# A change to a kernel

A Trainium2 kernel in raw Bass. Each change is traced through the code before it is run; then its result is given, and at the end why.

## The inputs

From the reference program:

~~~python
kernel_name = 'mk_cond_seq_d4_seqx_r8_fd9f0c'
~~~

The reference program's inputs, by name, type and shape:

~~~text
x: float32 [32, 32, 128]
condB_theta: float32 [32]
condB_phi: float32 [32]
itok_B_34_63: int32 [32]
fside_Bx16xSxS_0: float32 [32, 16, 32, 32]
itok_B_0_15: int32 [32]
condB_gatescore: float32 [32]
mask_Bx1xSxS_bk0: bool [32, 1, 32, 32]
L1_cond_W_ada: float32 [128, 256]
L1_cond_b_ada: float32 [256]
L1_cond_Wq: float32 [128, 128]
L1_cond_bq: float32 [128]
L1_cond_Wk: float32 [128, 128]
L1_cond_bk: float32 [128]
L1_cond_Wv: float32 [128, 128]
L1_cond_bv: float32 [128]
L1_cond_Wo: float32 [128, 128]
L1_cond_bo: float32 [128]
L1_cond_W1: float32 [128, 512]
L1_cond_b1: float32 [512]
L1_cond_W2: float32 [512, 128]
L1_cond_b2: float32 [128]
L1_cond_g2: float32 [128]
L1_cond_beta2: float32 [128]
L2_cond_down_W: float32 [32, 128]
L2_cond_down_b: float32 [32]
L2_cond_up_W: float32 [128, 32]
L2_cond_up_b: float32 [128]
L2_cond_expert_W: float32 [16, 32, 32]
L2_cond_expert_b: float32 [16, 32]
L2_cond_domain_emb: float32 [16, 32]
L2_cond_ln_gamma: float32 [128]
L2_cond_ln_beta: float32 [128]
L3_cond_Wq: float32 [128, 128]
L3_cond_bq: float32 [128]
L3_cond_Wk: float32 [128, 128]
L3_cond_bk: float32 [128]
L3_cond_Wv: float32 [128, 128]
L3_cond_bv: float32 [128]
L3_cond_Wo: float32 [128, 128]
L3_cond_bo: float32 [128]
L3_cond_W1: float32 [128, 512]
L3_cond_b1: float32 [512]
L3_cond_W2: float32 [512, 128]
L3_cond_b2: float32 [128]
L3_cond_gamma1: float32 [128]
L3_cond_beta1: float32 [128]
L3_cond_gamma2: float32 [128]
L3_cond_beta2: float32 [128]
~~~

## The kernel

This version passes the check below. Parts that the changes do not touch are left out, as marked.

~~~python
from contextlib import ExitStack
import numpy as np
import concourse.bass as bass
from concourse import mybir
F32 = mybir.dt.float32
BF16 = mybir.dt.bfloat16
I32 = mybir.dt.int32
U8 = mybir.dt.uint8
ALU = mybir.AluOpType
ACT = mybir.ActivationFunctionType
AX = mybir.AxisListType
B, S, D, F, H = 32, 32, 128, 512, 16
DH = D // H
P = 128
CHUNKS = 4
HB = B // CHUNKS
TOK = HB * S
TILES = TOK // P
TB = P // S
# ... lines 20 to 26 stand in the diff
MAGIC = 12582912.0
TWO_PI_HI = 6.28125
# ... lines 29 to 35 stand in the diff
        row_sums10 context10 attn_out10 transposes_mid10 ffn_in_010 ffn_in_110 ffn_in_210 ffn_in_310
        ffn_out_a10 ffn_out_b10 ffn_out_c10 adapter_transposes20 bv_out30 adapter_down20 adapter_expert20
        adapter_up20 transposes_in30 project_k30 project_q30 scores30 project_v30 row_sums30 context30
        attn_out30 transposes_mid30 ffn_in_030 ffn_in_130 ffn_in_230 ffn_in_330 ffn_out_a30 ffn_out_b30
# ... lines 40 to 52 left out
        project_v33 row_sums33 context33 attn_out33 transposes_mid33 ffn_in_033 ffn_in_133 ffn_in_233
        ffn_in_333 ffn_out_a33 ffn_out_b33 ffn_out_c33""",
    "DVE": """
        rotate_sines10 rotate10 ada_scale00 ada_rows00 small_operands00 one_hot_domains00 out_bias10
# ... lines 57 to 83 stand in the diff
        adapter_residual20 adapter_rstd20 rstd_in30 residual_in30 rstd_mid30 residual_mid30 gate_residual30
        rotate_sines11 rotate11 clear_v11 scale_mask11 rstd_in11 residual_in11 subtract_b11 rstd_mid11
        residual_mid11 adapter_residual21 adapter_rstd21 rstd_in31 residual_in31 rstd_mid31 residual_mid31
        gate_residual31 rotate_sines12 rotate12 clear_v12 scale_mask12 rstd_in12 residual_in12 subtract_b12
        rstd_mid12 residual_mid12 adapter_residual22 adapter_rstd22 rstd_in32 residual_in32 rstd_mid32
# ... lines 89 to 93 left out
for _name, _width in [("bq1", 1), ("bk1", 1), ("bv1", 1), ("g1", 1), ("beta1", 1), ("b11", FC),
                      ("bq3", 1), ("bk3", 1), ("bv3", 1), ("gin3", 1), ("bin3", 1), ("g3", 1),
                      ("beta3", 1), ("b13", FC), ("down_b", 1), ("down_wT", A)]:
    _at = sum(w for _, w in COLS.values())
    COLS[_name] = (_at, _width)
NCOLS = sum(w for _, w in COLS.values())
ROWS = ["ada_scale", "ada_shift", "bo1", "b21", "up_b", "ln_g", "ln_b", "bo3", "b23"]
CONSTS = {}
for _name, _width in [("ident", P), ("kspread", J), ("ones_diag", 32), ("causal", S),
                      ("freq", 1), ("turns", 1), ("phase", 1), ("to_tokens", P), ("expert_no", 1),
                      ("row_e", 1)]:
    _at = sum(w for _, w in CONSTS.values())
    CONSTS[_name] = (_at, _width)
NCONSTS = sum(w for _, w in CONSTS.values())
# ... lines 108 to 128 left out
def cond_seq(nc, x, fside, mask, cols, rows, consts, w_ada, w1, w3, experts, up_wT, scalars, steps,
             domains, out):
    with ExitStack() as ctx:
        def sb(name, shape, dt=F32):
            return ctx.enter_context(nc.sbuf_tensor(name, shape, dt))
        def sem(name):
            return ctx.enter_context(nc.semaphore(name))
        cols_sb = sb("cols_sb", [P, NCOLS])
        rows_sb = sb("rows_sb", [P, len(ROWS), D])
        const_sb = sb("const_sb", [P, NCONSTS])
        wada_sb = sb("wada_sb", [P, 2 * D])
        w_sb = {1: sb("w1_sb", [P, 5 * D + 2 * F]), 3: sb("w3_sb", [P, 5 * D + 2 * F])}
# ... lines 141 to 146 left out
        def col(name):
            at, width = COLS[name]
            return cols_sb[:, at:at + width]
        def row(name):
            return rows_sb[:, ROWS.index(name), :]
        def const(name, rows_=P):
            at, width = CONSTS[name]
            return const_sb[0:rows_, at:at + width]
        ident = const("ident")
        wq, wk, wv, wo, wf1, wf2, wo_turned = ({} for _ in range(7))
        for layer in (1, 3):
            w = w_sb[layer]
# ... lines 159 to 162 left out
        angle = sb("angle", [TB, B // TB, 8])
        turn = sb("turn", [TB, B // TB, 8])
        rot4 = sb("rot4", [TB, B // TB, 9])
        rot = sb("rot", [P, B // TB, 9])
        emb_e = sb("emb_e", [P, B])
        emb_t = sb("emb_t", [P, B])
        emb = sb("emb", [P, P])
        ada_seq = sb("ada_seq", [P, 2 * D])
        of_token = sb("of_token", [P, B, S])
        hot = sb("hot", [E + 1, 6, B])
        wselT = sb("wselT", [A, B, A])
# ... lines 174 to 180 stand in the diff
        def each(name, shape, dt=F32):
            return [sb(f"{name}_{c}", shape, dt) for c in range(CHUNKS)]
        xin = each("xin", [P, TILES, D])
        xrot = each("xrot", [P, TILES, D])
# ... lines 185 to 192 left out
        mv = each("mv", [P, TILES, 2])
        rstd = each("rstd", [P, TILES])
        feat = each("feat", [P, TOK])
        qT = each("qT", [P, TOK])
        ks = each("ks", [P, J, HB, S])
        vs = each("vs", [P, HB, J, 32])
        bias = sb("bias", [P, B, J, S])
        sc = each("sc", [P, HB, J, S])
        peak = each("peak", [P, HB, J])
        pt = each("pt", [P, HB, J, S])
        rsum = each("rsum", [P, TOK])
        ctxT = each("ctxT", [P, TOK])
        act = [k[:, :, :, :].rearrange("p j b s -> p (j b s)").rearrange("p (c n) -> p c n", c=FC) for k in ks]
        hid = [t[0:A, :] for t in ctxT]
        hid2 = [t[0:A, :] for t in rsum]
        ps = [ctx.enter_context(nc.psum_tensor(f"ps_{c}", [P, 4 * TOK], F32)) for c in range(CHUNKS)]
        def slot(c, i, width=TOK):
            return ps[c][:, i * TOK:i * TOK + width]
        def slot_tiles(c, i):
            return slot(c, i).rearrange("p (t n) -> p t n", t=TILES)
        (consts_in, cols_in, ada_rows_in, rows_in, wada_in, small_in, steps_in, up_in, expert_in,
         mask_in, out_done) = (
# ... lines 215 to 226 stand in the diff
            return [sem(f"{name}_{c}") for c in range(CHUNKS)]
        (mask_scaled, ada_made, modulated, transposed, feat_ready, stats_done, scale_made, normed, projected,
         k_spread, q_copied, v_spread, softmax_steps, subtracted, exped, prob_T, ctx_made,
         recip_made, ctx_ready, tokens_made, mid_ready, res_b_ready, mid_b_ready, ffn1_made, ffn_act, post_ready,
         adapter_made, down_act, adapter_steps) = (
            per_chunk(n) for n in ("mask_scaled", "ada_made", "modulated", "transposed", "feat_ready", "stats_done",
                                   "scale_made", "normed", "projected", "k_spread", "q_copied", "v_spread",
# ... lines 234 to 237 left out
        def upto(layer, count, each_layer):
            return (layer // 2) * each_layer + count
        TRANSPOSE = {"in1": 1, "mid1": 2, "adapter": 3, "in3": 4, "mid3": 5}
        PRODUCT = {"attn1": 1, "ffn1": 2, "up": 3, "attn3": 4, "ffn3": 5}
# ... lines 242 to 248 stand in the diff
            return ps[c][:, b0 * P:b1 * P].rearrange("p (n s) -> p n s", s=S)
        def peaks(c, b0=0, b1=HB):
            return peak[c][:, b0:b1, :].rearrange("p b j -> p (b j)").unsqueeze(2)\
                .to_broadcast([P, (b1 - b0) * J, S])
        LAST = CHUNKS - 1
        experts_ps, ebias_ps = ps[LAST][0:A, 0:A * B], ps[LAST][A:2 * A, 0:B]
        seq_ps = slot(2, 0)
        rot_ps, bo1_ps, bo3_ps = slot(1, 2, B // TB * 9), slot(1, 3, D), slot(0, 1, D)
        BANK = HB // 2
# ... lines 258 to 263 left out
        def _(sp):
            sp.dma_start(scalar_sb[:, :, :], scalars).then_inc(small_in, 16)
            sp.dma_start(const_sb[:, :], consts).then_inc(consts_in, 16)
            sp.dma_start(steps_sb[:, :], steps.partition_broadcast(P)).then_inc(steps_in, 16)
            sp.dma_start(xin[0][:, :, :], x[:, 0:TILES, :]).then_inc(x_in[0], 16)
# ... lines 269 to 283 stand in the diff
            for c in range(CHUNKS):
                sp.wait_ge(post_ready[c], 2 + TILES)
                dst = out.rearrange("(u b) s d -> (b s) u d", b=TB)[:, c * TILES:(c + 1) * TILES, :]
                sp.dma_start(dst, post[c][:, :, :]).then_inc(out_done, 16)
            sp.wait_ge(out_done, 16 * CHUNKS)
        @block.gpsimd
# ... lines 290 to 297 stand in the diff
            def scale_mask(layer, c):
                b0, b1 = c * HB, (c + 1) * HB
                pool.wait_ge(mask_in, 16 * G)
                pool.tensor_scalar(mask_b[:, b0:b1, :], mask_u8[:, b0:b1, :], MASKED, None,
                                   ALU.mult).then_inc(mask_scaled[c], 1)
            def add_row(dst, src, what):
                return pool.tensor_tensor(dst, src, what.unsqueeze(1).to_broadcast([P, TILES, D]), ALU.add)
# ... lines 305 to 311 left out
            def residual_mid(layer, c):
                pool.wait_ge(mid_ready[c], MIDDLE[f"mid{layer}"])
                pool.wait_ge(rows_in, 16)
                add_row(mid_b[c][:, :, :], mid[c][:, :, :], row(f"b2{layer}")).then_inc(mid_b_ready[c], 1)
            def gate_residual(layer, c):
                t0 = c * TILES
                gate = rot[:, t0:t0 + TILES, 8:9].to_broadcast([P, TILES, D])
                for n, (what, op) in enumerate([(res[c][:, :, :], ALU.subtract), (gate, ALU.mult),
                                                (res[c][:, :, :], ALU.add)]):
                    pool.wait_ge(mid_b_ready[c], upto(3, n + 1, 1))
# ... lines 322 to 329 left out
            def rotate_sines(layer, c):
                pool.wait_ge(x_in[min(c, 1)], 16 if c == 0 else 16 * (CHUNKS - 1))
                pool.wait_ge(rot_set, 1)
                t0 = c * TILES
                x5 = xin[c][:, :, :].rearrange("p t (i a f) -> p t i a f", a=2, f=2)
                sin_part = norm[c][:, :, :].rearrange("p t (i a f) -> p t i a f", a=2, f=2)
                s4 = rot[:, t0:t0 + TILES, 4:8].rearrange("p t (a f) -> p t a f", f=2)
                for i in range(2):
                    pool.tensor_tensor(sin_part[:, :, :, :, i], x5[:, :, :, :, 1 - i],
                                      s4[:, :, :, i].unsqueeze(2).to_broadcast([P, TILES, D // 4, 2]),
                                      ALU.mult).then_inc(modulated[c], 1)
            def rotate(layer, c):
                t0 = c * TILES
                x4 = xin[c][:, :, :].rearrange("p t (i f) -> p t i f", f=4)
                pool.tensor_tensor(xrot[c][:, :, :].rearrange("p t (i f) -> p t i f", f=4), x4,
                                  rot[:, t0:t0 + TILES, 0:4].unsqueeze(2).to_broadcast([P, TILES, D // 4, 4]),
                                  ALU.mult).then_inc(modulated[c], 1)
                pool.wait_ge(modulated[c], 3)
                pool.tensor_tensor(xrot[c][:, :, :], xrot[c][:, :, :], norm[c][:, :, :],
                                  ALU.add).then_inc(modulated[c], 1)
            run_steps("POOL", {
                "rotate_sines": rotate_sines, "rotate": rotate,
                "rstd_in": lambda layer, c: norm_scale(f"in{layer}", c), "clear_v": clear_v, "scale_mask": scale_mask,
                "residual_in": residual_in, "subtract_b": subtract_b,
                "rstd_mid": lambda layer, c: norm_scale(f"mid{layer}", c), "residual_mid": residual_mid,
                "gate_residual": gate_residual, "adapter_residual": adapter_residual,
# ... lines 356 to 376 stand in the diff
                    sca.preload_act_table_set("natural_log_exp_and_others")
                    tables[0] = "log_exp"
            log_exp_tables()
            def take_experts(layer, c):
                sca.wait_ge(sel_made, 1)
                sca.copy(wselT[:, :, :].rearrange("a b o -> a o b"),
                         experts_ps.rearrange("a (o b) -> a o b", b=B)).then_inc(sel_set, 1)
                sca.copy(ebias[:, :], ebias_ps).then_inc(sel_set, 1)
            def features(which, c, at_slot, affine=None):
                sca.wait_ge(transposed[c], TRANSPOSE[which])
                sca.wait_ge(cols_in, 16)
                if affine:
                    ins = sca.activation(feat[c][:, :], slot(c, at_slot), ACT.Identity, scale=col(affine[0]),
                                         bias=col(affine[1]))
                else:
                    ins = sca.activation(feat[c][:, :], slot(c, at_slot), ACT.Copy)
                ins.then_inc(feat_ready[c], 1)
            def features_in(layer, c):
# ... lines 395 to 400 stand in the diff
                sca.activation(qT[c][:, :], slot(c, 0), ACT.Identity, bias=col(f"bq{layer}")).then_inc(q_copied[c], 1)
            def spread_v(layer, c):
                sca.wait_ge(projected[c], upto(layer, 5, 5))
                sca.wait_ge(mask_scaled[c], 1)
                for g in range(G):
                    src = slot(c, 1)[g * 32:(g + 1) * 32, :].rearrange("p (n d) -> p n d", d=DH)
                    dst = vs[c][g * 32:(g + 1) * 32].rearrange("p b j f -> p (b j) f")
                    sca.copy(dst[:, :, g * DH:(g + 1) * DH], src).then_inc(v_spread[c], 1)
            def exps(layer, c):
                log_exp_tables()
                sca.wait_ge(softmax_steps[c], upto(layer, SOFTMAX_STEPS[layer], SOFTMAX_STEPS[1]))
                if layer == 1:
                    sca.wait_ge(subtracted[c], 1)
                sca.activation(rows_of(sc, c), rows_of(sc, c), ACT.Exp).then_inc(exped[c], 1)
            def recip(layer, c):
                log_exp_tables()
                sca.wait_ge(ctx_made[c], upto(layer, 1, 2))
                sca.activation(rsum[c][:, :], slot(c, 2), ACT.Ln).then_inc(recip_made[c], 1)
                sca.wait_ge(recip_made[c], upto(layer, 1, 2))
                sca.activation(rsum[c][:, :], rsum[c][:, :], ACT.Exp, scale=-1.0).then_inc(recip_made[c], 1)
            def gelu(layer, c, i):
                func = ACT.Gelu_apprx_sigmoid if layer == 1 else ACT.Gelu
                tables[0] = "gelu"
                sca.wait_ge(ffn1_made[c], upto(layer, 2 * (i // 2) + 2, FC))
                sca.activation(act[c][:, i, :], slot(c, i), func,
                               bias=col(f"b1{layer}")[:, i:i + 1]).then_inc(ffn_act[c], 1)
            def adapter_gelu(layer, c):
                sca.wait_ge(adapter_made[c], 1)
                tables[0] = "gelu"
                sca.activation(hid[c], slot(c, 0)[0:A, :], ACT.Gelu,
# ... lines 431 to 437 stand in the diff
                "adapter_features": lambda layer, c: features("adapter", c, 3), "adapter_gelu": adapter_gelu})
        @block.tensor
        def _(pe):
            def transpose_tiles(src, c, at_slot, tile_ready=None):
                for t in range(TILES):
                    if tile_ready:
# ... lines 444 to 454 stand in the diff
                      rot4[:, :, :].rearrange("p t c -> p (t c)"), start=True, stop=True).then_inc(rot_spread, 1)
            def choose_experts(layer, c):
                pe.wait_ge(expert_in, 48)
                pe.wait_ge(hot_set, 1)
                for o in range(A):
                    pe.matmul(experts_ps[:, o * B:(o + 1) * B], expert_sb[:, o * A:(o + 1) * A],
                              hot[:, 5, :], start=True, stop=True)
                pe.matmul(ebias_ps, expert_sb[0:E, A * A:A * A + A], hot[0:E, 5, :], start=True,
# ... lines 463 to 474 stand in the diff
                if layer == 1:
                    pe.wait_ge(rot_set, 1)
                else:
                    pe.wait_ge(post_ready[0], 1)
                pe.matmul(bo1_ps if layer == 1 else bo3_ps, col(f"bv{layer}").to_broadcast([P, P]), wo[layer], start=True,
# ... lines 480 to 486 stand in the diff
                    b0 = c * HB + t * TB
                    last = pe.matmul(ps[c][:, t * 2 * D:(t + 1) * 2 * D],
                                     of_token[:, b0:b0 + TB, :].rearrange("p b s -> p (b s)"),
                                     ada_seq[:, :], start=True, stop=True)
                last.then_inc(ada_made[c], 1)
            def transposes_in(layer, c):
                if layer == 1:
                    if c == 1:
                        pe.wait_ge(bo_set, 1)
                    transpose_tiles(res, c, 3, (modulated[c], 4 + TILES + 1))
# ... lines 497 to 507 stand in the diff
                pe.wait_ge(softmax_steps[c], 1 if layer == 1 else upto(3, 3, SOFTMAX_STEPS[1]))
                for b in range(HB):
                    for g in range(G):
                        at = 32 * group_in(g, b // BANK)
                        last = pe.matmul(slot(c, 1)[g * 32:(g + 1) * 32, b * 32:(b + 1) * 32],
                                         feat[c][:, b * S:(b + 1) * S], wv[layer][:, at:at + 32],
                                         start=True, stop=True)
                last.then_inc(projected[c], 1)
            def scores(layer, c):
                pe.wait_ge(small_set, 1)
                pe.wait_ge(k_spread[c], upto(layer, 1, 1))
                pe.wait_ge(q_copied[c], upto(layer, 1, 1))
                if layer == 1:
                    pe.wait_ge(mask_scaled[c], 2)
                for bank in range(2):
                    if layer == 1:
                        b0 = c * HB + bank * BANK
                        masks = mask_b[:, b0:b0 + BANK, :].unsqueeze(2).to_broadcast([P, BANK, J, S])
                    else:
                        masks = causal_b[:, :].unsqueeze(1).to_broadcast([P, BANK * J, S])
                    for quadrant in range(G):
                        g = group_in(quadrant, bank)
                        rows_g, rows_out = slice(g * 32, (g + 1) * 32), slice(quadrant * 32, (quadrant + 1) * 32)
                        pe.matmul(ps[c][rows_out, bank * BANK * P:(bank + 1) * BANK * P], ident_b[rows_g, rows_g],
                                  masks[rows_g], start=True, stop=False)
                for i in range(BANK):
                    for bank in range(2):
                        b = bank * BANK + i
                        for quadrant in range(G):
                            g = group_in(quadrant, bank)
                            rows_g, rows_out = slice(g * 32, (g + 1) * 32), slice(quadrant * 32, (quadrant + 1) * 32)
                            last = pe.matmul(ps[c][rows_out, b * P:(b + 1) * P], qT[c][rows_g, b * S:(b + 1) * S],
                                             ks[c][rows_g, :, b, :], start=False, stop=(i == BANK - 1))
                        if i == BANK - 1:
                            last.then_inc(projected[c], 1)
            def row_sums(layer, c):
                pe.wait_ge(prob_T[c], upto(layer, 1, 1))
                for j in range(J):
                    last = pe.matmul(slot(c, 2)[32 * j:32 * j + 32, :], const("ones_diag"), pt[c][:, :, j, :],
                                     start=True, stop=True)
                last.then_inc(ctx_made[c], 1)
            def context(layer, c):
                pe.wait_ge(v_spread[c], upto(layer, J, J))
                for b in range(HB):
                    for j in range(J):
                        last = pe.matmul(slot(c, 0)[32 * j:32 * j + 32, b * S:(b + 1) * S],
                                         vs[c][:, b, j, :], pt[c][:, b, j, :], start=True, stop=True)
                last.then_inc(ctx_made[c], 1)
            def attn_out(layer, c):
                pe.wait_ge(ctx_ready[c], upto(layer, 1, 1))
                for t in range(TILES):
                    last = pe.matmul(slot(c, 3)[:, t * D:(t + 1) * D], ctxT[c][:, t * P:(t + 1) * P],
                                     (wo, wo_turned)[t * TB // BANK][layer], start=True, stop=True)
                last.then_inc(tokens_made[c], 1)
# ... lines 562 to 567 left out
            def ffn_out(layer, c, parts):
                for t, i in parts:
                    pe.wait_ge(ffn_act[c], upto(layer, max(i + 1, 2), FC))
                    last = pe.matmul(slot(c, 0)[:, t * D:(t + 1) * D], act[c][:, i, t * P:(t + 1) * P],
                                     wf2[layer][:, i, :], start=(i == 0), stop=(i == FC - 1))
                if parts[-1] == (TILES - 1, FC - 1):
                    last.then_inc(tokens_made[c], 1)
# ... lines 575 to 577 left out
            def adapter_down(layer, c):
                pe.wait_ge(feat_ready[c], TRANSPOSE["adapter"])
                pe.matmul(slot(c, 0)[0:A, :], col("down_wT"), feat[c][:, :], start=True, stop=True)\
                    .then_inc(adapter_made[c], 1)
            def adapter_expert(layer, c):
                pe.wait_ge(down_act[c], 1)
                for b in range(HB):
                    last = pe.matmul(slot(c, 2)[0:A, b * S:(b + 1) * S], wselT[:, c * HB + b, :],
                                     hid[c][:, b * S:(b + 1) * S], start=True, stop=True)
                last.then_inc(adapter_made[c], 1)
            def adapter_up(layer, c):
                pe.wait_ge(adapter_steps[c], 1)
                pe.wait_ge(up_in, 16)
                for t in range(TILES):
                    last = pe.matmul(slot(c, 0)[:, t * D:(t + 1) * D], hid2[c][:, t * P:(t + 1) * P], up_sb[:, :],
                                     start=True, stop=True)
                last.then_inc(tokens_made[c], 1)
# ... lines 595 to 607 left out
        def _(dve):
# ... lines 609 to 613 left out
            def reduce_angle(a, t, turns, phase):
                link(dve.tensor_scalar(t, a, 1 / (2 * np.pi), turns, ALU.mult, ALU.add))
                link(dve.tensor_scalar(t, t, MAGIC, None, ALU.add))
                link(dve.tensor_scalar(t, t, -MAGIC, None, ALU.add))
                link(dve.scalar_tensor_tensor(a, t, -TWO_PI_HI, a, ALU.mult, ALU.add))
# ... lines 619 to 625 stand in the diff
                src = scalar_sb[:, which, :]
                for i in (0, 1):
                    dve.tensor_scalar(angle[:, :, 2 * which + i], src, float(np.pi / 2), None, ALU.add)
                dve.tensor_copy(angle[:, :, 4 + 2 * which], src)
                last = dve.tensor_scalar(angle[:, :, 5 + 2 * which], src, -1.0, None, ALU.mult)
            link(last)
            reduce_angle(angle[:, :, :], turn[:, :, :], 0.0, 0.0).then_inc(angles_set, 1)
            dve.wait_ge(consts_in, 16)
            dve.wait_ge(steps_in, 16)
            link(dve.tensor_copy(emb_t[:, :], steps_sb[:, :]))
            link(dve.tensor_scalar(emb_e[:, :], emb_t[:, :], 40.0, const("freq"), ALU.mult, ALU.mult))
            reduce_angle(emb_e[:, :], emb_t[:, :], const("turns"), const("phase")).then_inc(emb_angle, 1)
            dve.wait_ge(rot_spread, 1)
            dve.tensor_copy(rot[:, :, :].rearrange("p t c -> p (t c)"), rot_ps).then_inc(rot_set, 1)
            def one_hot_domains(layer, c):
# ... lines 641 to 643 left out
                dve.tensor_tensor(hot[:, 3, :], hot[:, 0, :], hot[:, 2, :], ALU.is_equal)
                link(dve.tensor_scalar(hot[:, 1, :], hot[:, 2, :], const("expert_no", E + 1), None, ALU.is_equal))
                link(dve.scalar_tensor_tensor(hot[:, 4, :], hot[:, 1, :], const("row_e", E + 1), hot[:, 3, :],
                                              ALU.subtract, ALU.mult))
# ... lines 648 to 653 stand in the diff
                n = NORM[which] * STAT_STEPS
                for t in range(TILES):
                    if tile_ready:
                        dve.wait_ge(tile_ready[0], tile_ready[1] + t)
                    dve.bn_stats(stats[c][:, t, :], src[c][:, t, :]).then_inc(stats_done[c], 1)
# ... lines 659 to 668 stand in the diff
            def rotate_sines(layer, c):
                dve.wait_ge(x_in[min(c, 1)], 16 if c == 0 else 16 * (CHUNKS - 1))
                dve.wait_ge(rot_set, 1)
                t0 = c * TILES
                x5 = xin[c][:, :, :].rearrange("p t (i a f) -> p t i a f", a=2, f=2)
                sin_part = norm[c][:, :, :].rearrange("p t (i a f) -> p t i a f", a=2, f=2)
                s4 = rot[:, t0:t0 + TILES, 4:8].rearrange("p t (a f) -> p t a f", f=2)
                for i in range(2):
                    dve.tensor_tensor(sin_part[:, :, :, :, i], x5[:, :, :, :, 1 - i],
                                      s4[:, :, :, i].unsqueeze(2).to_broadcast([P, TILES, D // 4, 2]),
                                      ALU.mult).then_inc(modulated[c], 1)
            def rotate(layer, c):
                t0 = c * TILES
                x4 = xin[c][:, :, :].rearrange("p t (i f) -> p t i f", f=4)
                dve.tensor_tensor(xrot[c][:, :, :].rearrange("p t (i f) -> p t i f", f=4), x4,
                                  rot[:, t0:t0 + TILES, 0:4].unsqueeze(2).to_broadcast([P, TILES, D // 4, 4]),
                                  ALU.mult).then_inc(modulated[c], 1)
                dve.wait_ge(modulated[c], 3)
                dve.tensor_tensor(xrot[c][:, :, :], xrot[c][:, :, :], norm[c][:, :, :],
                                  ALU.add).then_inc(modulated[c], 1)
            def ada_scale(layer, c):
                dve.wait_ge(ada_rows_in, 16)
                link(dve.tensor_scalar(row("ada_scale"), row("ada_scale"), 1.0, None, ALU.add))
            def ada_rows(layer, c):
                dve.wait_ge(seq_made, 1)
                dve.tensor_tensor(ada_seq[:, :], seq_ps, rows_sb[:, 0:2, :].rearrange("p r n -> p (r n)"),
                                  ALU.add).then_inc(emb_set, 1)
            def stats_in1(layer, c):
                dve.wait_ge(modulated[c], 4)
# ... lines 698 to 704 stand in the diff
                                             ada[:, t, 0, :], ALU.subtract, ALU.mult).then_inc(modulated[c], 1)
                for t in range(TILES):
                    dve.wait_ge(modulated[c], 4 + t + 1)
                    dve.scalar_tensor_tensor(res[c][:, t, :], norm[c][:, t, :], rstd[c][:, t:t + 1],
                                             ada[:, t, 1, :], ALU.mult, ALU.add).then_inc(modulated[c], 1)
            def out_bias(layer, c):
                dve.wait_ge(bo_made, layer // 2 + 1)
                dve.wait_ge(rows_in, 16)
                if layer == 3:
                    dve.wait_ge(adapter_made[0], 2)
                dve.tensor_tensor(bo_all[:, layer // 2, :], bo1_ps if layer == 1 else bo3_ps, row(f"bo{layer}"),
                                  ALU.add).then_inc(bo_set, 1)
            def spread_k(layer, c):
                dve.wait_ge(projected[c], upto(layer, 1, 5))
                dve.wait_ge(cols_in, 16)
                dve.scalar_tensor_tensor(ks[c][:, :, :, :].rearrange("p j b s -> p j (b s)"),
                                         slot(c, 2).unsqueeze(1).to_broadcast([P, J, TOK]), col(f"bk{layer}"),
                                         const("kspread").unsqueeze(2).to_broadcast([P, J, TOK]), ALU.add,
                                         ALU.mult).then_inc(k_spread[c], 1)
            banks = [(0, BANK), (BANK, HB)]
            def add_bias(layer, c):
                dve.wait_ge(bias_in[c], 16)
                for i, (b0, b1) in enumerate(banks):
                    dve.wait_ge(projected[c], 3 + i)
                    dve.tensor_tensor(rows_of(sc, c, b0, b1), score_rows(c, b0, b1),
                                      bias[:, c * HB + b0:c * HB + b1].rearrange("p b j s -> p (b j) s"),
                                      ALU.add).then_inc(softmax_steps[c], 1)
            def peaks_of(layer, c):
                for i, (b0, b1) in enumerate(banks):
                    if layer == 1:
                        dve.wait_ge(softmax_steps[c], i + 1)
                    else:
                        dve.wait_ge(projected[c], upto(3, 3 + i, 5))
# ... lines 738 to 740 left out
            def subtract_a(layer, c):
                bank = banks[0]
                dve.wait_ge(softmax_steps[c], 3 if layer == 1 else upto(3, 1, SOFTMAX_STEPS[1]))
                dve.tensor_tensor(rows_of(sc, c, *bank), rows_of(sc, c, *bank) if layer == 1 else score_rows(c, *bank),
                                  peaks(c, *bank), ALU.subtract).then_inc(softmax_steps[c], 1)
            def subtract_b(layer, c):
                bank = banks[1]
                dve.wait_ge(softmax_steps[c], upto(3, 2, SOFTMAX_STEPS[1]))
                dve.tensor_tensor(rows_of(sc, c, *bank), score_rows(c, *bank), peaks(c, *bank),
                                  ALU.subtract).then_inc(softmax_steps[c], 1)
            def transpose_probs(layer, c):
                dve.wait_ge(exped[c], upto(layer, 1, 1))
                dve.transpose(pt[c][:, :, :, :].rearrange("p b j s -> p (b j s)"),
                              sc[c][:, :, :, :].rearrange("p b j s -> p (b j s)")).then_inc(prob_T[c], 1)
            def normalise(layer, c):
                dve.wait_ge(ctx_made[c], upto(layer, 2, 2))
                dve.wait_ge(recip_made[c], upto(layer, 2, 2))
                dve.tensor_tensor(ctxT[c][:, :], slot(c, 0), rsum[c][:, :], ALU.mult).then_inc(ctx_ready[c], 1)
            def middle(layer, c):
                dve.wait_ge(tokens_made[c], PRODUCT[f"attn{layer}"])
                dve.wait_ge(res_b_ready[c], upto(layer, 1, 1))
                dve.tensor_tensor(mid[c][:, :, :], slot_tiles(c, 3), res_b[c][:, :, :],
                                  ALU.add).then_inc(mid_ready[c], 1)
# ... lines 764 to 767 left out
            def after_ffn(layer, c):
                dve.wait_ge(tokens_made[c], PRODUCT[f"ffn{layer}"])
                if layer == 1:
                    dve.wait_ge(mid_b_ready[c], 1)
                    dve.tensor_tensor(post[c][:, :, :], slot_tiles(c, 0), mid_b[c][:, :, :],
                                      ALU.add).then_inc(post_ready[c], 1)
                else:
                    dve.wait_ge(mid_b_ready[c], upto(3, 4, 1))
                    for t in range(TILES):
                        dve.scalar_tensor_tensor(post[c][:, t, :], slot_tiles(c, 0)[:, t, :],
                                                 rot[:, c * TILES + t, 8:9], mid_b[c][:, t, :], ALU.mult,
                                                 ALU.add).then_inc(post_ready[c], 1)
            def adapter_bias(layer, c):
                dve.wait_ge(adapter_made[c], 2)
                dve.tensor_tensor(hid2[c].rearrange("a (b s) -> a b s", b=HB),
                                  slot(c, 2)[0:A, :].rearrange("a (b s) -> a b s", b=HB),
                                  ebias[:, c * HB:(c + 1) * HB].unsqueeze(2).to_broadcast([A, HB, S]),
                                  ALU.add).then_inc(adapter_steps[c], 1)
            def adapter_out(layer, c):
                dve.wait_ge(tokens_made[c], PRODUCT["up"])
                dve.wait_ge(post_ready[c], 2)
                dve.tensor_tensor(mid[c][:, :, :], slot_tiles(c, 0), post_b[c][:, :, :],
                                  ALU.add).then_inc(mid_ready[c], 1)
# ... lines 791 to 797 stand in the diff
                for t in range(TILES):
                    dve.wait_ge(adapter_steps[c], 1 + t + 1)
                    dve.scalar_tensor_tensor(res[c][:, t, :], norm[c][:, t, :], rstd[c][:, t:t + 1],
                                             row("ln_b"), ALU.mult, ALU.add).then_inc(adapter_steps[c], 1)
# ... lines 802 to 805 left out
            run_steps("DVE", {
# ... lines 807 to 809 left out
                "spread_k": spread_k, "add_bias": add_bias, "peaks": peaks_of, "subtract_a": subtract_a,
# ... lines 811 to 814 left out
def kernel(**inputs):
# ... lines 816 to 836 left out
    fside = a["fside_Bx16xSxS_0"].reshape(B, G, J, S, S).transpose(3, 0, 1, 2, 4)
# ... lines 838 to 864 left out
~~~

## The check

Each version is built for the chip and then run in the instruction-level simulator with its race detector on. The run must end, and the outputs must be finite and agree with the reference within bounds. A version can fail by a data race, a semaphore race, a deadlock, NaN or inf, wrong values, a read of memory that it has not written, or a refusal by the build. The simulator fills memory that was never written with NaN and refuses most reads of bytes that still belong to an earlier tile.

## Change 1, to the kernel above

~~~diff
--- before.py
+++ after.py
@@ -20,7 +20,6 @@
 G = D // 32
 J = 32 // DH
 FC = F // P
-NQKV = 3 * D
 A, E = 32, 16
 EPS = 1e-5
 MASKED = -1e30
@@ -29,7 +28,6 @@
 TWO_PI_LO = 2 * np.pi - TWO_PI_HI
 PI_BELOW = 3.1415925
 NSTAT = 6
-WARM_UP = (10, 4, 2)
 ORDER = {
     "PE": """
         bv_out10 choose_experts00 ada10 transposes_in10 project_k10 project_q10 scores10 project_v10
@@ -57,27 +55,27 @@
         stats_in10 modulate10 spread_k10 add_bias10 peaks10 subtract_a10 transpose_probs10 normalise10
         middle10 norm_mid10 after_ffn10 out_bias30 adapter_bias20 adapter_out20 adapter_norm20
         stats_adapted30 norm_in30 spread_k30 peaks30 subtract_a30 subtract_b30 transpose_probs30 normalise30
-        middle30 norm_mid30 after_ffn30 stats_in11 modulate11 spread_k11 add_bias11 peaks11 subtract_a11
+        middle30 norm_mid30 after_ffn30 stats_in11 modulate11 add_bias11 peaks11 subtract_a11
         transpose_probs11 normalise11 middle11 norm_mid11 after_ffn11 adapter_bias21 adapter_out21
-        adapter_norm21 stats_adapted31 norm_in31 spread_k31 peaks31 subtract_a31 subtract_b31
-        transpose_probs31 normalise31 middle31 norm_mid31 after_ffn31 stats_in12 modulate12 spread_k12
-        add_bias12 peaks12 subtract_a12 transpose_probs12 normalise12 middle12 norm_mid12 after_ffn12
-        adapter_bias22 adapter_out22 adapter_norm22 stats_adapted32 norm_in32 spread_k32 peaks32
-        subtract_a32 subtract_b32 transpose_probs32 normalise32 middle32 norm_mid32 after_ffn32 stats_in13
-        modulate13 spread_k13 add_bias13 peaks13 subtract_a13 transpose_probs13 normalise13 middle13
-        norm_mid13 after_ffn13 adapter_bias23 adapter_out23 adapter_norm23 stats_adapted33 norm_in33
-        spread_k33 peaks33 subtract_a33 subtract_b33 transpose_probs33 normalise33 middle33 norm_mid33
-        after_ffn33""",
+        adapter_norm21 stats_adapted31 norm_in31 peaks31 subtract_a31 subtract_b31 transpose_probs31
+        normalise31 middle31 norm_mid31 after_ffn31 stats_in12 modulate12 add_bias12 peaks12 subtract_a12
+        transpose_probs12 normalise12 middle12 norm_mid12 after_ffn12 adapter_bias22 adapter_out22
+        adapter_norm22 stats_adapted32 norm_in32 peaks32 subtract_a32 subtract_b32 transpose_probs32
+        normalise32 middle32 norm_mid32 after_ffn32 stats_in13 modulate13 add_bias13 peaks13 subtract_a13
+        transpose_probs13 normalise13 middle13 norm_mid13 after_ffn13 adapter_bias23 adapter_out23
+        adapter_norm23 stats_adapted33 norm_in33 peaks33 subtract_a33 subtract_b33 transpose_probs33
+        normalise33 middle33 norm_mid33 after_ffn33""",
     "ACT": """
         take_experts00 features_in10 copy_q10 exps10 spread_v10 recip10 features_mid10 gelu_010 gelu_110
         gelu_210 gelu_310 adapter_features20 adapter_gelu20 features_in30 copy_q30 exps30 spread_v30 recip30
-        features_mid30 gelu_030 gelu_130 gelu_230 gelu_330 features_in11 copy_q11 exps11 spread_v11 recip11
-        features_mid11 gelu_011 gelu_111 gelu_211 gelu_311 adapter_features21 adapter_gelu21 features_in31
-        copy_q31 exps31 spread_v31 recip31 features_mid31 gelu_031 gelu_131 gelu_231 gelu_331 features_in12
-        copy_q12 exps12 spread_v12 recip12 features_mid12 gelu_012 gelu_112 gelu_212 gelu_312
-        adapter_features22 adapter_gelu22 features_in32 copy_q32 exps32 spread_v32 recip32 features_mid32
-        gelu_032 gelu_132 gelu_232 gelu_332 features_in13 copy_q13 exps13 spread_v13 recip13 features_mid13
-        gelu_013 gelu_113 gelu_213 gelu_313 adapter_features23 adapter_gelu23 features_in33 copy_q33 exps33
+        features_mid30 gelu_030 gelu_130 gelu_230 gelu_330 features_in11 spread_k11 copy_q11 exps11
+        spread_v11 recip11 features_mid11 gelu_011 gelu_111 gelu_211 gelu_311 adapter_features21
+        adapter_gelu21 features_in31 spread_k31 copy_q31 exps31 spread_v31 recip31 features_mid31 gelu_031
+        gelu_131 gelu_231 gelu_331 features_in12 spread_k12 copy_q12 exps12 spread_v12 recip12
+        features_mid12 gelu_012 gelu_112 gelu_212 gelu_312 adapter_features22 adapter_gelu22 features_in32
+        spread_k32 copy_q32 exps32 spread_v32 recip32 features_mid32 gelu_032 gelu_132 gelu_232 gelu_332
+        features_in13 spread_k13 copy_q13 exps13 spread_v13 recip13 features_mid13 gelu_013 gelu_113
+        gelu_213 gelu_313 adapter_features23 adapter_gelu23 features_in33 spread_k33 copy_q33 exps33
         spread_v33 recip33 features_mid33 gelu_033 gelu_133 gelu_233 gelu_333""",
     "POOL": """
         clear_v10 scale_mask10 rstd_in10 residual_in10 subtract_b10 rstd_mid10 residual_mid10
@@ -174,7 +172,7 @@
         ebias = sb("ebias", [A, B])
         bo_all = sb("bo_all", [P, 2, D])
         half_pow = sb("half_pow", [P, TILES])
-        warm = sb("warm", [P, 4 * P], BF16)
+        k_bias = sb("k_bias", [P, 2, J])
         mask_b = sb("mask_b", [P, B, S], BF16)
         ident_b = sb("ident_b", [P, P], BF16)
         causal_b = sb("causal_b", [P, S], BF16)
@@ -215,12 +213,11 @@
             sem(n) for n in ("consts_in", "cols_in", "ada_rows_in", "rows_in", "wada_in", "small_in",
                              "steps_in", "up_in", "expert_in", "mask_in", "out_done"))
         w_in = {1: sem("w1_in"), 3: sem("w3_in")}
-        wqkv_in = sem("wqkv_in")
         x_in = [sem("x_in_0"), sem("x_in_rest")]
         bias_in = [sem(f"bias_in_{c}") for c in range(CHUNKS)]
-        (pool_setup, warm_set, token_map_set, angles_set, sin_set, rot_spread, rot_set, emb_angle, emb_silu, emb_set,
+        (pool_setup, angles_set, sin_set, rot_spread, rot_set, emb_angle, emb_silu, emb_set,
          dve_steps, hot_set, sel_made, sel_set, bo_made, bo_set, small_set, seq_made) = (
-            sem(n) for n in ("pool_setup", "warm_set", "token_map_set", "angles_set", "sin_set", "rot_spread", "rot_set", "emb_angle",
+            sem(n) for n in ("pool_setup", "angles_set", "sin_set", "rot_spread", "rot_set", "emb_angle",
                              "emb_silu", "emb_set", "dve_steps", "hot_set", "sel_made",
                              "sel_set", "bo_made", "bo_set", "small_set", "seq_made"))
         def per_chunk(name):
@@ -242,7 +239,7 @@
         NORM = {"in1": 0, "mid1": 1, "adapter": 2, "in3": 3, "mid3": 4}
         NORMED = {"mid1": 1, "in3": 2, "mid3": 3}
         MIDDLE = {"mid1": 1, "adapter": 2, "mid3": 3}
-        STAT_STEPS = 2 * TILES + 1
+        STAT_STEPS = 2 * TILES
         def rows_of(tensor, c, b0=0, b1=HB):
             return tensor[c][:, b0:b1].rearrange("p b j s -> p (b j) s")
         def score_rows(c, b0=0, b1=HB):
@@ -269,15 +266,13 @@
             sp.dma_start(wada_sb[:, :], w_ada).then_inc(wada_in, 16)
             sp.dma_start(rows_sb[:, 0:2, :], rows[0:2, :].partition_broadcast(P)).then_inc(ada_rows_in, 16)
             sp.dma_start(cols_sb[:, :], cols).then_inc(cols_in, 16)
-            sp.dma_start(w_sb[1][:, 0:NQKV], w1[:, 0:NQKV]).then_inc(wqkv_in, 16)
+            sp.dma_start(w_sb[1][:, :], w1).then_inc(w_in[1], 16)
+            sp.dma_start(rows_sb[:, 2:, :], rows[2:, :].partition_broadcast(P)).then_inc(rows_in, 16)
+            for c in range(1, CHUNKS):
+                sp.dma_start(xin[c][:, :, :], x[:, c * TILES:(c + 1) * TILES, :]).then_inc(x_in[1], 16)
             for g in range(G):
                 sp.dma_start(mask_u8[g * S:(g + 1) * S, :, :], mask).then_inc(mask_in, 16)
-            for c in range(1, CHUNKS):
-                sp.dma_start(xin[c][:, :, :], x[:, c * TILES:(c + 1) * TILES, :]).then_inc(x_in[1], 16)
-            sp.dma_start(bias[:, 0:HB], fside[:, 0:HB]).then_inc(bias_in[0], 16)
-            sp.dma_start(w_sb[1][:, NQKV:], w1[:, NQKV:]).then_inc(w_in[1], 16)
-            sp.dma_start(rows_sb[:, 2:, :], rows[2:, :].partition_broadcast(P)).then_inc(rows_in, 16)
-            for c in range(1, CHUNKS):
+            for c in range(CHUNKS):
                 b0, b1 = c * HB, (c + 1) * HB
                 sp.dma_start(bias[:, b0:b1], fside[:, b0:b1]).then_inc(bias_in[c], 16)
             sp.dma_start(w_sb[3][:, :], w3).then_inc(w_in[3], 16)
@@ -290,8 +285,13 @@
         def _(pool):
             pool.memset(half_pow[:, :], -0.5).then_inc(pool_setup, 1)
             pool.memset(emb[:, B:P], 0.0).then_inc(pool_setup, 1)
+            pool.wait_ge(consts_in, 16)
+            pool.tensor_copy(of_token[:, :, :],
+                             ident[:, 0:B].unsqueeze(2).to_broadcast([P, B, S])).then_inc(pool_setup, 1)
             def norm_scale(which, c):
                 pool.wait_ge(stats_done[c], (NORM[which] + 1) * STAT_STEPS)
+                pool.tensor_scalar(rstd[c][:, :], mv[c][:, :, 1], EPS, 1.0, ALU.add, ALU.mult).then_inc(scale_made[c], 1)
+                pool.wait_ge(scale_made[c], 2 * NORM[which] + 1)
                 pool.tensor_tensor(rstd[c][:, :], rstd[c][:, :], half_pow[:, :], ALU.pow).then_inc(scale_made[c], 1)
             def clear_v(layer, c):
                 pool.memset(vs[c][:, :, :, :], 0.0).then_inc(mask_scaled[c], 1)
@@ -356,21 +356,19 @@
                 "adapter_rstd": lambda layer, c: norm_scale("adapter", c)})
         @block.scalar
         def _(sca):
+            sca.preload_act_table_set("silu_and_others")
+            sca.wait_ge(angles_set, 1)
+            sca.activation(rot4[:, :, 0:8], angle[:, :, :], ACT.Sin).then_inc(sin_set, 1)
+            sca.wait_ge(emb_angle, 1)
+            sca.activation(emb_t[:, :], emb_e[:, :], ACT.Sin).then_inc(sin_set, 1)
+            sca.wait_ge(sin_set, 2)
+            sca.activation(emb[:, 0:B], emb_t[:, :], ACT.Silu).then_inc(emb_silu, 1)
             sca.dma_start(domain_sb[:, :], domains.partition_broadcast(E + 1)).then_inc(expert_in, 16)
             sca.dma_start(expert_sb[0:E, :], experts).then_inc(expert_in, 16)
             at = CONSTS["ident"][0]
             sca.dma_start(expert_sb[E:E + 1, 0:A * A].rearrange("p (o a) -> p o a", o=A),
                           consts[0:A, at:at + A].unsqueeze(0)).then_inc(expert_in, 16)
             sca.dma_start(up_sb[:, :], up_wT).then_inc(up_in, 16)
-            sca.preload_act_table_set("silu_and_others")
-            sca.wait_ge(consts_in, 16)
-            sca.copy(of_token[:, :, :], ident[:, 0:B].unsqueeze(2).to_broadcast([P, B, S])).then_inc(token_map_set, 1)
-            sca.wait_ge(angles_set, 1)
-            sca.activation(rot4[:, :, 0:8], angle[:, :, :], ACT.Sin).then_inc(sin_set, 1)
-            sca.wait_ge(emb_angle, 1)
-            sca.activation(emb_t[:, :], emb_e[:, :], ACT.Sin).then_inc(sin_set, 1)
-            sca.wait_ge(sin_set, 2)
-            sca.activation(emb[:, 0:B], emb_t[:, :], ACT.Silu).then_inc(emb_silu, 1)
             tables = ["silu"]
             def log_exp_tables():
                 if tables[0] != "log_exp":
@@ -395,6 +393,13 @@
                 features(f"in{layer}", c, 3, ("gin3", "bin3") if layer == 3 else None)
             def features_mid(layer, c):
                 features(f"mid{layer}", c, 0, (f"g{layer}", f"beta{layer}"))
+            def spread_k(layer, c):
+                sca.wait_ge(projected[c], upto(layer, 1, 5))
+                sca.wait_ge(small_set, 1)
+                for j in range(J):
+                    last = sca.activation(ks[c][:, j].rearrange("p b s -> p (b s)"), slot(c, 2), ACT.Identity,
+                                          scale=const("kspread")[:, j:j + 1], bias=k_bias[:, layer // 2, j:j + 1])
+                last.then_inc(k_spread[c], 1)
             def copy_q(layer, c):
                 sca.wait_ge(cols_in, 16)
                 sca.wait_ge(projected[c], upto(layer, 2, 5))
@@ -431,7 +436,7 @@
                                bias=col("down_b")[0:A, :]).then_inc(down_act[c], 1)
             run_steps("ACT", {
                 "take_experts": take_experts,
-                "features_in": features_in, "copy_q": copy_q, "spread_v": spread_v, "exps": exps, "recip": recip,
+                "features_in": features_in, "spread_k": spread_k, "copy_q": copy_q, "spread_v": spread_v, "exps": exps, "recip": recip,
                 "features_mid": features_mid, "gelu_0": lambda layer, c: gelu(layer, c, 0),
                 "gelu_1": lambda layer, c: gelu(layer, c, 1), "gelu_2": lambda layer, c: gelu(layer, c, 2),
                 "gelu_3": lambda layer, c: gelu(layer, c, 3),
@@ -444,11 +449,6 @@
                         pe.wait_ge(tile_ready[0], tile_ready[1] + t)
                     last = pe.transpose(slot(c, at_slot)[:, t * P:(t + 1) * P], src[c][:, t, :], ident)
                 last.then_inc(transposed[c], 1)
-            def keep_clock(count):
-                for _ in range(count):
-                    pe.matmul(ps[0][:, 2 * TOK:4 * TOK], warm[:, 0:P], warm[:, :], start=True, stop=True)
-            pe.wait_ge(warm_set, 1)
-            keep_clock(WARM_UP[0])
             pe.wait_ge(consts_in, 16)
             pe.wait_ge(sin_set, 1)
             pe.matmul(rot_ps, const("to_tokens", TB),
@@ -463,12 +463,10 @@
                           stop=False)
                 pe.matmul(ebias_ps, expert_sb[0:E, A * A + A:A * A + 2 * A], hot[0:E, 1, :],
                           start=False, stop=True).then_inc(sel_made, 1)
-            keep_clock(WARM_UP[1])
             pe.wait_ge(wada_in, 16)
             pe.wait_ge(emb_silu, 1)
-            pe.wait_ge(pool_setup, 2)
+            pe.wait_ge(pool_setup, 3)
             pe.matmul(seq_ps, emb[:, :], wada_sb[:, :], start=True, stop=True).then_inc(seq_made, 1)
-            keep_clock(WARM_UP[2])
             def bv_out(layer, c):
                 pe.wait_ge(w_in[layer], 16)
                 pe.wait_ge(cols_in, 16)
@@ -480,7 +478,6 @@
                           stop=True).then_inc(bo_made, 1)
             def ada(layer, c):
                 pe.wait_ge(emb_set, 1)
-                pe.wait_ge(token_map_set, 1)
                 if c == LAST:
                     pe.wait_ge(sel_set, 2)
                 for t in range(TILES):
@@ -497,11 +494,11 @@
                 else:
                     transpose_tiles(norm, c, 3, (normed[c], (NORMED["in3"] - 1) * TILES + 1))
             def project_k(layer, c):
-                pe.wait_ge(wqkv_in if layer == 1 else w_in[3], 16)
+                pe.wait_ge(w_in[layer], 16)
                 pe.wait_ge(feat_ready[c], TRANSPOSE[f"in{layer}"])
                 pe.matmul(slot(c, 2), wk[layer], feat[c][:, :], start=True, stop=True).then_inc(projected[c], 1)
             def project_q(layer, c):
-                pe.wait_ge(wqkv_in if layer == 1 else w_in[3], 16)
+                pe.wait_ge(w_in[layer], 16)
                 pe.wait_ge(feat_ready[c], TRANSPOSE[f"in{layer}"])
                 pe.matmul(slot(c, 0), wq[layer], feat[c][:, :], start=True, stop=True).then_inc(projected[c], 1)
             def project_v(layer, c):
@@ -619,7 +616,6 @@
                 link(dve.scalar_tensor_tensor(a, t, -float(TWO_PI_LO), a, ALU.mult, ALU.add))
                 link(dve.tensor_scalar(a, a, phase, PI_BELOW, ALU.add, ALU.min))
                 return dve.tensor_scalar(a, a, -PI_BELOW, None, ALU.max)
-            dve.memset(warm[:, :], 0.0).then_inc(warm_set, 1)
             dve.wait_ge(small_in, 16)
             link(dve.tensor_copy(rot4[:, :, 8], scalar_sb[:, 2, :]))
             for which in range(2):
@@ -648,6 +644,9 @@
                 dve.tensor_scalar(hot[:, 5, :], hot[:, 4, :], const("row_e", E + 1), None,
                                   ALU.add).then_inc(hot_set, 1)
             def small_operands(layer, c):
+                dve.wait_ge(cols_in, 16)
+                for i in range(2):
+                    dve.tensor_scalar(k_bias[:, i, :], const("kspread"), col(f"bk{1 + 2 * i}"), None, ALU.mult)
                 dve.tensor_copy(causal_b[:, :], const("causal"))
                 dve.tensor_copy(ident_b[:, :], ident).then_inc(small_set, 1)
             def norm_stats(which, c, src, tile_ready=None):
@@ -659,10 +658,8 @@
                 for t in range(TILES):
                     dve.wait_ge(stats_done[c], n + t + 1)
                     dve.bn_aggr(mv[c][:, t, :], stats[c][:, t, :]).then_inc(stats_done[c], 1)
-                dve.wait_ge(stats_done[c], n + 2 * TILES)
-                dve.tensor_scalar(rstd[c][:, :], mv[c][:, :, 1], EPS, None, ALU.add).then_inc(stats_done[c], 1)
             def norm_apply(which, c, src):
-                dve.wait_ge(scale_made[c], NORM[which] + 1)
+                dve.wait_ge(scale_made[c], 2 * (NORM[which] + 1))
                 for t in range(TILES):
                     dve.tensor_scalar(norm[c][:, t, :], src[c][:, t, :], mv[c][:, t, 0:1], rstd[c][:, t:t + 1],
                                       ALU.subtract, ALU.mult).then_inc(normed[c], 1)
@@ -698,7 +695,7 @@
                 norm_stats("in1", c, xrot)
             def modulate(layer, c):
                 dve.wait_ge(ada_made[c], 1)
-                dve.wait_ge(scale_made[c], NORM["in1"] + 1)
+                dve.wait_ge(scale_made[c], 2 * (NORM["in1"] + 1))
                 ada = ps[c][:, 0:2 * TOK].rearrange("p (t r n) -> p t r n", t=TILES, r=2)
                 for t in range(TILES):
                     dve.scalar_tensor_tensor(norm[c][:, t, :], xrot[c][:, t, :], mv[c][:, t, 0:1],
@@ -791,7 +788,7 @@
                 dve.wait_ge(mid_ready[c], MIDDLE["adapter"])
                 norm_stats("adapter", c, mid)
             def adapter_norm(layer, c):
-                dve.wait_ge(scale_made[c], NORM["adapter"] + 1)
+                dve.wait_ge(scale_made[c], 2 * (NORM["adapter"] + 1))
                 for t in range(TILES):
                     dve.scalar_tensor_tensor(norm[c][:, t, :], mid[c][:, t, :], mv[c][:, t, 0:1], row("ln_g"),
                                              ALU.subtract, ALU.mult).then_inc(adapter_steps[c], 1)
~~~

### Trace

1. Hunks in order.
- `NQKV` and `WARM_UP` are deleted.
- `ORDER`: `spread_k` for chunks 1 to 3 leaves DVE and stands in ACT between `features_in` and `copy_q`. `spread_k10` and `spread_k30` stay on DVE.
- `warm` becomes `k_bias` [128, 2, 4].
- Semaphores `wqkv_in`, `warm_set` and `token_map_set` are deleted.
- `STAT_STEPS` goes from 5 to 4.
- SP: w1 is one DMA, and the x, mask, rows and bias loads are reordered.
- Pool: it writes `of_token` (third `pool_setup`) and the EPS step into `rstd` (an added `scale_made`).
- ACT: the of_token copy goes, and its DMAs move below the silu step. `spread_k` is added.
- PE: the warm matmuls and their wait go. `pool_setup` is waited to 3, `token_map_set` is dropped, and projections wait on `w_in[layer]`.
- DVE: the warm memset and EPS step go, `small_operands` writes `k_bias`, and `scale_made` targets double.

2. Sizes. DH = 8, J = 4, G = 4, HB = 8, TOK = 256, TILES = 2. `ps[c]` is 1024 fp32, two banks: slots 0 and 1 in the first, 2 and 3 in the second. `warm` was 1 KiB per partition and `k_bias` is 32 bytes, so space shrinks.

3. Removed names. `wqkv_in`, `warm_set`, `token_map_set` and `NQKV` have no remaining use in printed lines. The slices in lines 159-162 are not shown and stay undecided. w1 arrives whole under `w_in[1]` with +16, and `bv_out`, `project_k` and `project_q` wait for 16. `project_v` follows `project_q` on PE and inherits that wait.

4. SP counts. `x_in[1]` gets three increments of 16, against the wait `16 * (CHUNKS - 1)` = 48. `mask_in` gets 4 x 16 = 64 = `16 * G`. `bias_in[c]` gets 16 each, now from one loop 0 to 3. Those loads wait for no compute, so the order cannot block anything.

5. `of_token` on Pool. Source and destination are SBUF, and `pool.wait_ge(consts_in, 16)` precedes the read of `ident`. Is the reader covered? PE executes `pe.wait_ge(pool_setup, 3)` before `seq_ps`, and `ada` comes later on PE. The three increments are all Pool's and 3 is their total, so emb's memset is included too. Value: `ident[p, b]` over s, as before.

6. ACT start. Could moving the DMAs below `emb_silu` close a cycle? ACT waits `angles_set`, which DVE gives after `small_in`, and `emb_angle`, after `consts_in` and `steps_in`. DVE then waits `rot_spread`, which PE gives after `sin_set` 1, ACT's first Sin. None of these needs expert_sb, domain_sb or up_sb. `choose_experts` needs `expert_in` 48, issued once ACT passes silu. No cycle.

7. Warm matmuls gone. They wrote `ps[0]` columns 512:1024, the second bank. Does anything lean on those zeros or written-bits? Chunk 0 writes slot 3 by transposes and slot 2 by `project_k` with `start=True`. `scores` opens each bank and quadrant with `start=True` over all 512 columns. Nothing reads the zeros.

8. `norm_stats` counts. in1: n = 0, bn_stats gives 1 and 2, bn_aggr waits 1 and 2 and gives 3 and 4. Pool waits `(0 + 1) * 4` = 4. adapter: n = 8, ends 12, Pool waits 12. mid3: n = 16, ends 20, Pool waits 20. Only DVE increments it, so no early increment can fill a count.

9. `norm_scale`. in1: tensor_scalar gives 1, Pool waits `2 * 0 + 1` = 1, pow gives 2, and `modulate` waits 2. adapter: 5 then 6, and `adapter_norm` waits 6. mid3: 9 then 10, and `norm_apply` waits 10. Pool's order for chunk 0, rstd_in1, mid1, adapter, in3, mid3, matches NORM.

10. Does Pool overwrite `rstd` while DVE still reads the previous norm? Pool's write follows `stats_done` from bn_aggr, behind the earlier apply in DVE's queue, which the Trainium skill's PSUM page calls strict FIFO. Does DVE overwrite `mv` while Pool reads column 1? The next bn_aggr comes after an apply that waited for the even `scale_made`, given after Pool's read. The apply's read of `mv` on DVE, once guarded by the deleted wait for n + 4, is now guarded through Pool's wait on all four stats and `scale_made`. Both operands are in SBUF, so Pool's lack of PSUM access is no matter.

11. `k_bias` producer. `dve.wait_ge(cols_in, 16)` covers bk1 and bk3; `consts_in` was waited in DVE's prologue. i = 0 takes `bk1`, i = 1 takes `bk3`; output and input are both [128, 4]. `small_set` is raised by the `ident_b` copy behind both in the FIFO queue. No DVE instruction reads `k_bias`.

12. `spread_k` arithmetic. Identity gives k * kspread_j + bk * kspread_j, equal to (k + bk) * kspread_j. `layer // 2` is 0 for layer 1 and 1 for layer 3. `ks[c][:, j]` flattens to [128, 256], matching slot 2, for j = 0, 1 and 3 alike. Per-partition scale and bias are accepted operands of ACTIVATE per the ScalarE page, and a PSUM source is legal. That page also lists identity-type fillers in every table set.

13. Visibility on ACT. Its own `consts_in` wait was removed; who covers kspread? `sca.wait_ge(small_set, 1)` comes from DVE after DVE's wait on `consts_in`. That same wait covers `k_bias`.

14. `spread_k` semaphores. Chunk 1, layer 1: projected 1 comes from `project_k`; layer 3 waits 5 + 1 = 6. Only the fourth activation raises `k_spread`, so its count is 1 then 2, and `scores` waits 1 then 2. ACT is FIFO, so that increment stands behind the first three.

15. Banks and reuse. Could PE hit bank two while ACT reads slot 2? `project_q` writes slot 0, the other bank, and `scores` waits for both `k_spread` and `q_copied`. `add_bias` on DVE waits projected 3, so it cannot read early. `ks` aliases `act`: ACT's layer 3 write waits for projected 6, from a PE matmul after layer 1's `ffn_out` reads. The old gelu writes are ACT's own, and the same wait covers them, since PE waited for `ffn_act` before those reads. `bo1_ps` in ps_1's second bank is released by `bo_set` before `transposes_in11`.

16. What did DVE lose with its projected-1 wait in chunks 1 to 3? Its next steps, `add_bias` (projected 3) and `peaks` (layer 3: 8), wait for later PE work. On ACT, `features_in`, `spread_k`, `copy_q` follow PE's transposes, project_k, project_q, as printed for chunk 0. PE's order for middle chunks is left out. No cycle appears.

17. Weighing. No fault appears on the printed lines. The riskiest new access is ACT's read of slot 2 and write of `ks`, closed by `pe.wait_ge(k_spread[c], upto(layer, 1, 1))` before `scores`. Next is Pool's read of `mv`, closed by the doubled `scale_made` waits. The forecast is a pass, with residual doubt in left-out lines that might use old names or counts.

Verdict before the run: it passes the check (chance of passing: 91 in 100).

### Result

The version passed the check.

## Why change 1 passed

A near version failed with a data race:

~~~text
PsumBankConflict: PSUM bank conflict (core 0): DVE READ(ps_0) and the earlier Activation READ(ps_0) both use PSUM bank 1, partitions 0-31, and nothing orders them: the earlier instruction is Activation instruction #11 and engine DVE is only synchronized with Activation instructions through #10.
Prior Instruction I-311 : ACT Activation wait:S[small_set]>=1 out=[dt.float32@ks_0_set+512:[[1024, 128], [1, 256]]] in=[dt.float32@ps_0_set+512:[[1024, 128], [1, 256]], dt.float32@k_bias_set+2:[[8, 128], [1, 1]], dt.float32@const_sb_set+130:[[329, 128], [1, 1]], 0] func=ActivationFunctionType.Identity  update:S[q_copied_0]++1
[cut]
~~~

From that version to this one (the hunks that bear on the fault; 2 others are left out):

~~~diff
--- before.py
+++ after.py
@@ -57,28 +56,26 @@
         middle10 norm_mid10 after_ffn10 out_bias30 adapter_bias20 adapter_out20 adapter_norm20
         stats_adapted30 norm_in30 spread_k30 peaks30 subtract_a30 subtract_b30 transpose_probs30 normalise30
-        middle30 norm_mid30 after_ffn30 stats_in11 modulate11 spread_k11 add_bias11 peaks11 subtract_a11
+        middle30 norm_mid30 after_ffn30 stats_in11 modulate11 add_bias11 peaks11 subtract_a11
         transpose_probs11 normalise11 middle11 norm_mid11 after_ffn11 adapter_bias21 adapter_out21
-        adapter_norm21 stats_adapted31 norm_in31 spread_k31 peaks31 subtract_a31 subtract_b31
-        transpose_probs31 normalise31 middle31 norm_mid31 after_ffn31 stats_in12 modulate12 spread_k12
-        add_bias12 peaks12 subtract_a12 transpose_probs12 normalise12 middle12 norm_mid12 after_ffn12
-        adapter_bias22 adapter_out22 adapter_norm22 stats_adapted32 norm_in32 spread_k32 peaks32
-        subtract_a32 subtract_b32 transpose_probs32 normalise32 middle32 norm_mid32 after_ffn32 stats_in13
-        modulate13 spread_k13 add_bias13 peaks13 subtract_a13 transpose_probs13 normalise13 middle13
-        norm_mid13 after_ffn13 adapter_bias23 adapter_out23 adapter_norm23 stats_adapted33 norm_in33
-        spread_k33 peaks33 subtract_a33 subtract_b33 transpose_probs33 normalise33 middle33 norm_mid33
-        after_ffn33""",
+        adapter_norm21 stats_adapted31 norm_in31 peaks31 subtract_a31 subtract_b31 transpose_probs31
+        normalise31 middle31 norm_mid31 after_ffn31 stats_in12 modulate12 add_bias12 peaks12 subtract_a12
+        transpose_probs12 normalise12 middle12 norm_mid12 after_ffn12 adapter_bias22 adapter_out22
+        adapter_norm22 stats_adapted32 norm_in32 peaks32 subtract_a32 subtract_b32 transpose_probs32
+        normalise32 middle32 norm_mid32 after_ffn32 stats_in13 modulate13 add_bias13 peaks13 subtract_a13
+        transpose_probs13 normalise13 middle13 norm_mid13 after_ffn13 adapter_bias23 adapter_out23
+        adapter_norm23 stats_adapted33 norm_in33 peaks33 subtract_a33 subtract_b33 transpose_probs33
+        normalise33 middle33 norm_mid33 after_ffn33""",
     "ACT": """
-        take_experts00 features_in10 spread_k_rest10 copy_q10 exps10 spread_v10 recip10 features_mid10
-        gelu_010 gelu_110 gelu_210 gelu_310 adapter_features20 adapter_gelu20 features_in30 spread_k_rest30
-        copy_q30 exps30 spread_v30 recip30 features_mid30 gelu_030 gelu_130 gelu_230 gelu_330 features_in11
-        spread_k_rest11 copy_q11 exps11 spread_v11 recip11 features_mid11 gelu_011 gelu_111 gelu_211
-        gelu_311 adapter_features21 adapter_gelu21 features_in31 spread_k_rest31 copy_q31 exps31 spread_v31
-        recip31 features_mid31 gelu_031 gelu_131 gelu_231 gelu_331 features_in12 spread_k_rest12 copy_q12
-        exps12 spread_v12 recip12 features_mid12 gelu_012 gelu_112 gelu_212 gelu_312 adapter_features22
-        adapter_gelu22 features_in32 spread_k_rest32 copy_q32 exps32 spread_v32 recip32 features_mid32
-        gelu_032 gelu_132 gelu_232 gelu_332 features_in13 spread_k_rest13 copy_q13 exps13 spread_v13 recip13
-        features_mid13 gelu_013 gelu_113 gelu_213 gelu_313 adapter_features23 adapter_gelu23 features_in33
-        spread_k_rest33 copy_q33 exps33 spread_v33 recip33 features_mid33 gelu_033 gelu_133 gelu_233
-        gelu_333""",
+        take_experts00 features_in10 copy_q10 exps10 spread_v10 recip10 features_mid10 gelu_010 gelu_110
+        gelu_210 gelu_310 adapter_features20 adapter_gelu20 features_in30 copy_q30 exps30 spread_v30 recip30
+        features_mid30 gelu_030 gelu_130 gelu_230 gelu_330 features_in11 spread_k11 copy_q11 exps11
+        spread_v11 recip11 features_mid11 gelu_011 gelu_111 gelu_211 gelu_311 adapter_features21
+        adapter_gelu21 features_in31 spread_k31 copy_q31 exps31 spread_v31 recip31 features_mid31 gelu_031
+        gelu_131 gelu_231 gelu_331 features_in12 spread_k12 copy_q12 exps12 spread_v12 recip12
+        features_mid12 gelu_012 gelu_112 gelu_212 gelu_312 adapter_features22 adapter_gelu22 features_in32
+        spread_k32 copy_q32 exps32 spread_v32 recip32 features_mid32 gelu_032 gelu_132 gelu_232 gelu_332
+        features_in13 spread_k13 copy_q13 exps13 spread_v13 recip13 features_mid13 gelu_013 gelu_113
+        gelu_213 gelu_313 adapter_features23 adapter_gelu23 features_in33 spread_k33 copy_q33 exps33
+        spread_v33 recip33 features_mid33 gelu_033 gelu_133 gelu_233 gelu_333""",
     "POOL": """
         clear_v10 scale_mask10 rstd_in10 residual_in10 subtract_b10 rstd_mid10 residual_mid10
@@ -397,11 +394,11 @@
             def features_mid(layer, c):
                 features(f"mid{layer}", c, 0, (f"g{layer}", f"beta{layer}"))
-            def spread_k_rest(layer, c):
+            def spread_k(layer, c):
                 sca.wait_ge(projected[c], upto(layer, 1, 5))
                 sca.wait_ge(small_set, 1)
-                for j in range(KD, J):
-                    sca.activation(ks[c][:, j].rearrange("p b s -> p (b s)"), slot(c, 2), ACT.Identity,
-                                   scale=const("kspread")[:, j:j + 1],
-                                   bias=k_bias[:, layer // 2, j:j + 1]).then_inc(q_copied[c], 1)
+                for j in range(J):
+                    last = sca.activation(ks[c][:, j].rearrange("p b s -> p (b s)"), slot(c, 2), ACT.Identity,
+                                          scale=const("kspread")[:, j:j + 1], bias=k_bias[:, layer // 2, j:j + 1])
+                last.then_inc(k_spread[c], 1)
             def copy_q(layer, c):
                 sca.wait_ge(cols_in, 16)
@@ -517,5 +514,5 @@
                 pe.wait_ge(small_set, 1)
                 pe.wait_ge(k_spread[c], upto(layer, 1, 1))
-                pe.wait_ge(q_copied[c], upto(layer, J - KD + 1, J - KD + 1))
+                pe.wait_ge(q_copied[c], upto(layer, 1, 1))
                 if layer == 1:
                     pe.wait_ge(mask_scaled[c], 2)
@@ -718,7 +715,7 @@
                 dve.wait_ge(projected[c], upto(layer, 1, 5))
                 dve.wait_ge(cols_in, 16)
-                dve.scalar_tensor_tensor(ks[c][:, 0:KD].rearrange("p j b s -> p j (b s)"),
-                                         slot(c, 2).unsqueeze(1).to_broadcast([P, KD, TOK]), col(f"bk{layer}"),
-                                         const("kspread")[:, 0:KD].unsqueeze(2).to_broadcast([P, KD, TOK]), ALU.add,
+                dve.scalar_tensor_tensor(ks[c][:, :, :, :].rearrange("p j b s -> p j (b s)"),
+                                         slot(c, 2).unsqueeze(1).to_broadcast([P, J, TOK]), col(f"bk{layer}"),
+                                         const("kspread").unsqueeze(2).to_broadcast([P, J, TOK]), ALU.add,
                                          ALU.mult).then_inc(k_spread[c], 1)
             banks = [(0, BANK), (BANK, HB)]
~~~

The weak place is slot 2 of `ps[c]`, columns 512 to 767, at the start of the tensor's second bank. In this version one engine per chunk reads it for the key spread. DVE keeps `spread_k10` and `spread_k30`. For chunks 1 to 3, `spread_k` stands only in the ACT list, where four activations cover `for j in range(J)` and the last raises `k_spread`.

The near version split one spread between both engines. DVE took `ks[c][:, 0:KD]`, while `spread_k_rest` on ACT took `range(KD, J)`, with both reading `slot(c, 2)`. Both waited for the same `projected[c]` count and neither waited for the other.

The message names that pair: ACT reading `ps_0_set+512` into `ks_0_set+512`, which is j = 2, and a DVE read of the same bank 1, partitions 0-31. The DVE instruction is cut, so the DVE `spread_k` is likely.

The deciding rule is in the message and the Trainium skill's PSUM page. Two engines may not use one bank and quadrant at once, read against read included.

Afterwards `scores` writes both banks only behind `pe.wait_ge(k_spread[c], upto(layer, 1, 1))` and the `q_copied` wait. DVE's next score reads wait for `projected` 3 in layer 1 and 8 in layer 3. A chip run is not run.

The trace in hindsight. The forecast was right. Steps 14 to 16 decided it: one `k_spread` increment behind four activations, PE held until then, and DVE's next reads behind later `projected` counts. The recounts hold: statistics 4, 12 and 20; `scale_made` 2, 6 and 10; `x_in[1]` 48; `mask_in` 64. Step 15 tested PE and `add_bias` against the slot 2 read, but never stated that two reads alone conflict, which is the near version's fault. Step 3 left the weight slices open and step 16 rested partly on the left-out PE order. The pass settles both for the simulator only.

To carry over. When a PSUM evacuation is moved or divided between ScalarE and VectorE, list every reader of each bank and quadrant and find the wait that orders them. Two reads of one bank and quadrant by different engines, released by the same matmul semaphore and with nothing else that orders them, already conflict.
